# A change to a kernel

A Trainium2 kernel in raw Bass. Each change is traced through the code before it is run; then its result is given, and at the end why.

## The inputs

From the reference program:

~~~python
kernel_name = 'mk_decoder_postln_d2_seqx_r8_1349e8'
~~~

The reference program's inputs, by name, type and shape:

~~~text
x: float32 [4, 256, 256]
ctx_1024: float32 [4, 256, 128]
mask_BxS2_bf1: bool [4, 256]
L0_attn_weight_qkv: float32 [768, 256]
L0_attn_weight_out: float32 [256, 256]
L0_xattn_in_proj_w: float32 [256, 128]
L0_xattn_conv_w: float32 [256, 4]
L0_xattn_conv_b: float32 [256]
L0_xattn_x_proj_w: float32 [40, 256]
L0_xattn_dt_proj_w: float32 [256, 8]
L0_xattn_dt_proj_b: float32 [256]
L0_xattn_A_log: float32 [256, 16]
L0_xattn_D: float32 [256]
L0_ffn_Wr: float32 [256, 8]
L0_ffn_br: float32 [8]
L0_ffn_Wd: float32 [8, 256, 16]
L0_ffn_bd: float32 [8, 16]
L0_ffn_Wu: float32 [8, 16, 256]
L0_ffn_bu: float32 [8, 256]
L1_attn_Wq: float32 [256, 256]
L1_attn_Wk: float32 [256, 256]
L1_attn_Wv: float32 [256, 256]
L1_attn_Wo: float32 [256, 256]
L1_xattn_Wq: float32 [256, 2048]
L1_xattn_Wk: float32 [128, 1024]
L1_xattn_Wv: float32 [128, 1024]
L1_xattn_Wo: float32 [2048, 256]
L1_ffn_Wg: float32 [256, 8]
L1_ffn_W1: float32 [8, 256, 352]
L1_ffn_W3: float32 [8, 256, 352]
L1_ffn_W2: float32 [8, 352, 256]
L1_ffn_sw1: float32 [256, 352]
L1_ffn_sw3: float32 [256, 352]
L1_ffn_sw2: float32 [352, 256]
~~~

## The kernel

This version passes the check below. Parts that the changes do not touch are left out, as marked.

~~~python
from contextlib import ExitStack
import numpy as np
import concourse.bass as bass
from concourse import mybir
F32 = mybir.dt.float32
BF16 = mybir.dt.bfloat16
U32 = mybir.dt.uint32
U8 = mybir.dt.uint8
ALU = mybir.AluOpType
ACT = mybir.ActivationFunctionType
AX = mybir.AxisListType
P = 128
B, S, D = 4, 256, 256
T = B * S
NT = T // P
KD = D // P
HEADS, DH = 16, 16
CTX = 128
DI, DS, DC, DR = 256, 16, 4, 8
E, R = 8, 16
XH, XKV, XD = 16, 8, 128
HID = 352
HC = [(0, 128), (128, 128), (256, 96)]
# ... lines 24 to 34 left out
    def inc(self, step=1):
        self.n += step
        _LAST[:] = [(self.sem, self.n)]
        return self.sem, step
    def nth(self, i, step=1):
        return self.sem, (i + 1) * step
# ... lines 41 to 43 left out
    def inc(self):
        _LAST[:] = [(self.sem, self.value)]
        return self.sem, 1
class Banks:
    def __init__(self, ctx, nc, name, n):
        self.banks = [ctx.enter_context(nc.psum_tensor(f"{name}{i}", [P, 512], F32)) for i in range(n)]
        self.filled = Signal(ctx, nc, f"{name}_filled")
        self.drained = [Signal(ctx, nc, f"{name}{i}_drained") for i in range(n)]
        self.table, self.used = {}, 0
    def take(self, pe, *use):
        i, k = self.used % len(self.banks), self.used // len(self.banks)
        assert use not in self.table
        self.table[use] = (i, k, self.used)
        self.used += 1
        if k:
            pe.wait_ge(self.drained[i].sem, k)
        return self.banks[i]
    def get(self, eng, *use):
        i, _, n = self.table[use]
        eng.wait_ge(*self.filled.nth(n))
        return self.banks[i]
    def full(self, *use):
        return self.filled.nth(self.table[use][2])
    def drain(self, *use):
        i, k, _ = self.table[use]
        return Drained(self.drained[i].sem, k + 1)
    def empty(self, *use):
        i, k, _ = self.table[use]
        return self.drained[i].sem, k + 1
class Engine:
    def __init__(self, eng):
        self.eng, self.passed = eng, {}
    def wait_ge(self, sem, value):
        if self.passed.get(id(sem), 0) < value:
            self.eng.wait_ge(sem, value)
            self.passed[id(sem)] = value
# ... lines 80 to 124 left out
    assert all(next(stage, None) is None for stage in running.values())
def decoder(nc, a, out):
    ctx = ExitStack()
    with ctx:
        def sb(name, shape, dt=F32):
            return ctx.enter_context(nc.sbuf_tensor(name, shape, dt))
        def signal(name):
            return Signal(ctx, nc, name)
        x_tok = sb("x_tok", [P, NT, D])
        ctx_t = sb("ctx_t", [CTX, T])
# ... lines 135 to 141 stand in the diff
        u = sb("u", [P, 2, B, S])
        du = sb("du", [P, 2, B, S])
        silu_z = sb("silu_z", [P, 2, D])
# ... lines 145 to 163 left out
        spread = sb("spread", [E, P])
        rope = sb("rope", [P, 2, 3, 8])
# ... lines 166 to 192 left out
        one, one_again = arena("arena_one", 13872)
        x0_feat = one([KD, T])
        in_pt = one([DI])
        x_pt = one([2, 2 * DS + DR])
        dt_pt = one([DI])[2 * DS:2 * DS + DR, :]
        w_qkv = one([KD, 3 * D])
        x_pad = one([2, S + DC - 1])
        tmp_a = one([2, S])
        tmp_b = one([2, S])
        bcd = one([T])[0:2 * DS + DR, :]
        one_again()
# ... lines 204 to 219 stand in the diff
        w_1 = one([E, KD, HID])
        w_3 = one([E, KD, HID])
        e_gate = one([3 * P])
        e_hid = one([2, 3 * P])
        ws_3 = e_hid.rearrange("p a b -> p (a b)")[:, 0:KD * HID].rearrange("p (k c) -> p k c", k=KD)
        ws_1 = one([KD, HID])
        w_g = one([KD, E])
        tri = one([P], BF16)
        ones = one([P], BF16)
        dump = one([NT])
        ebase = one([E])
        two, two_again = arena("arena_two", 18080)
# ... lines 232 to 274 left out
        psum = Banks(ctx, nc, "psum", 4)
        x_psum = Banks(ctx, nc, "x_psum", 3)
        o_psum = Banks(ctx, nc, "o_psum", 1)
        names = """ld_attn0 ld_ssm ld_const ld_moe0 ld_x ld_rope ld_attn1 ld_xattn ld_w13 ld_w2 ld_shared ld_route
            ld_ws2
            zeroed xd_scattered xd_loaded oe_stored oe_gathered0 oe_gathered1 oe_gathered2 oe_gathered3
            out_stored act_step dve_step
            pool_step pads_clear final_ready u_ready conv_ready size_ready softplus_ready softplus_t
            softplus_w softplus_ln
            delta_ready a_ready a_exp s0_arg s0_exp o0_ready decay_ready decay_used
# ... lines 285 to 291 stand in the diff
        def bc_rows(b):
            return bc_dram[:, :, b, :].rearrange("j n s -> (j n) s")
        def bc_here(k):
# ... lines 295 to 301 left out
        def added(k):
            b, n, who = k // DS, k % DS, ADD[k // DS]
            before = sum(x == who for x in ADD[:b])
            if who == "T":
                return sg["y_added_pe"].nth(before * DS + n)
# ... lines 307 to 313 stand in the diff
        def T2(t, b):
            return t[:, 2 * b:2 * b + 2, :]
        @block.tensor
        def _(eng):
            pe = Engine(eng)
            mm, tr = nc.tensor.matmul, nc.tensor.transpose
            def turn(name, b, tiles, psum=psum):
                ps = psum.take(pe, name, b)
                for k in range(KD):
                    for h in range(2):
                        ins = tr(ps[:, k * S + h * P:k * S + h * P + P], tiles(h, k), ident[:, :])
                ins.then_inc(*psum.filled.inc())
            def project(name, b, feat, w):
# ... lines 327 to 330 left out
                ins.then_inc(*psum.filled.inc())
            def ssm_front(b):
# ... lines 333 to 338 left out
                ins.then_inc(*psum.filled.inc())
# ... lines 340 to 345 left out
                ins.then_inc(*psum.filled.inc())
# ... lines 347 to 352 left out
                ins.then_inc(*psum.filled.inc())
# ... lines 354 to 357 left out
            def qkv0(t):
                for name, c0, c1 in (("qk0", 0, 512), ("v0", 512, 768)):
# ... lines 360 to 363 left out
                    ins.then_inc(*psum.filled.inc())
# ... lines 365 to 379 left out
            def ssm(b):
# ... lines 381 to 395 left out
                ins.then_inc(*psum.filled.inc())
                yield
                yield
            def moe0(b):
# ... lines 400 to 409 left out
                ins.then_inc(*psum.filled.inc())
# ... lines 411 to 413 left out
                ins.then_inc(*psum.filled.inc())
# ... lines 415 to 418 left out
                pe.wait_ge(*sg["w_ready"].nth(b))
# ... lines 420 to 422 left out
                ins.then_inc(*psum.filled.inc())
# ... lines 424 to 426 left out
                ps = psum.take(pe, "spread0", b)
                mm(ps[:, 0:S], spread[:, :], w_e_t[:, :], start=True, stop=True).then_inc(*psum.filled.inc())
# ... lines 429 to 431 left out
                ps = psum.take(pe, "out0", b)
                for h in range(2):
                    mm(ps[:, h * D:(h + 1) * D], h_w[:, h * P:(h + 1) * P], w_u[:, :], start=True, stop=False)
                    ins = mm(ps[:, h * D:(h + 1) * D], w_e_t[:, h * P:(h + 1) * P], b_u[:, :], start=False, stop=True)
                ins.then_inc(*psum.filled.inc())
                yield
                yield
            def attn1(b):
                pe.wait_ge(*sg["x3_ready"].nth(2 * b + 1))
                pe.wait_ge(*loaded("ld_attn1"))
                turn("x3t", b, lambda h, k: x_tok[:, 2 * b + h, k * P:(k + 1) * P])
                yield
                pe.wait_ge(*psum.empty("x3t", b))
                for h in range(2):
                    ps = psum.take(pe, "qk1", b, h)
                    for k in range(KD):
                        ins = mm(ps[:, :], x_feat[:, k, h * P:(h + 1) * P], w_qk1[:, k, :],
                                 start=(k == 0), stop=(k == KD - 1))
                    ins.then_inc(*psum.filled.inc())
# ... lines 451 to 467 stand in the diff
                for g in range(4 + 2):
                    if 1 <= g < 5:
                        c = g - 1
                        pe.wait_ge(*psum.empty("s1a", b, c))
                        ps = psum.take(pe, "pta", b, c)
                        for j in range(4):
# ... lines 474 to 482 stand in the diff
                    if 1 <= g < 5:
                        c = g - 1
                        for i in range(2):
                            pe.wait_ge(*psum.empty("s1b", b, 2 * c + 1))
                            ps = psum.take(pe, "ptb", b, c, i)
                            for j in range(4):
# ... lines 489 to 498 stand in the diff
                        c = g - 2
                        pe.wait_ge(*psum.empty("pta", b, c))
                        pe.wait_ge(*psum.empty("ptb", b, c, 0))
                        pe.wait_ge(*psum.empty("ptb", b, c, 1))
                        ps = psum.take(pe, "ov1", b, c)
                        for j in range(4):
                            h = 4 * c + j
                            o = ps[32 * j:32 * j + 32, 0:S]
                            mm(o, v_aug[:, 0, h, :], p_t0[:, c % 2, j, :], start=True, stop=False)
                            ins = mm(o[:, P:S], v_aug[:, 1, h, :], p_t1[:, c % 2, j, :], start=False, stop=True)
                        ins.then_inc(*psum.filled.inc())
                    yield
                for h in range(2):
# ... lines 512 to 516 left out
                    ins.then_inc(*psum.filled.inc())
# ... lines 518 to 526 left out
            def fold(_):
                pe.wait_ge(*loaded("ld_xattn"))
                for h in range(XH):
# ... lines 530 to 532 left out
                    mm(ps[:, D:2 * D], wx_v[:, h // 2, :], m_o[:, h, :], start=True, stop=True).then_inc(
# ... lines 534 to 536 left out
            def xattn(b):
# ... lines 538 to 544 left out
                for i in range(XH + 5):
                    if i >= 5:
# ... lines 547 to 552 left out
                        ins.then_inc(*(o_psum.filled if h == XH - 1 else sg["ox_used"]).inc())
                    if 4 <= i < XH + 4:
# ... lines 555 to 560 left out
                        ins.then_inc(*x_psum.filled.inc())
                    yield
                    if 1 <= i < XH + 1:
# ... lines 564 to 569 left out
                        ins.then_inc(*x_psum.filled.inc())
                    if 3 <= i < XH + 3:
                        h = i - 3
                        pe.wait_ge(*sg["pn_ready"].nth(2 * (b * XH + h) + 1))
# ... lines 574 to 578 left out
                        ins.then_inc(*x_psum.filled.inc())
                    if i < XH:
# ... lines 581 to 584 left out
                        ins.then_inc(*x_psum.filled.inc())
# ... lines 586 to 600 left out
            def shared_hidden(hf, chunks):
                for c in chunks:
                    c0, m = HC[c]
# ... lines 604 to 663 left out
        def _(eng):
            v = Engine(eng)
            V = nc.vector
            def lk(ins, signal=None):
                ins.then_inc(*(signal or sg["dve_step"]).inc())
                v.wait_ge(*last())
# ... lines 670 to 689 left out
            def add_branch(b, name, *use):
                def get(k):
                    ps = psum.get(v, name, *use)
                    V.tensor_tensor(ln_r[:, k, :, :].rearrange("p a b -> p (a b)"), ps[:, :],
                                    T2(x_tok, b).rearrange("p a b -> p (a b)"),
                                    ALU.add).then_inc(*psum.drain(name, *use).inc())
# ... lines 696 to 772 left out
            def ssm(b):
# ... lines 774 to 776 left out
                for i in range(DS + 3):
                    k = b * DS + i
                    if i >= 4 and ADD[b] == "D":
# ... lines 780 to 787 left out
                        V.tensor_tensor(y_sum[:, :, :],
                                        state[:, (k - 1) % NSTATE, :, :] if i == 4 else y_sum[:, :, :],
                                        state[:, k % NSTATE, :, :], ALU.add).then_inc(*sg["y_added_dve"].inc())
                    if i < DS and DRIVE[b] == "D":
# ... lines 792 to 795 left out
                        V.tensor_tensor(drive[:, k % NB, :, :], du[:, :, b, :],
                                        bc_all[:, k % NBC, 0, :].unsqueeze(1).broadcast_to([P, 2, S]),
                                        ALU.mult).then_inc(*sg["driven_dve"].inc())
                    if 1 <= i <= DS:
# ... lines 800 to 804 left out
                        V.tensor_tensor_scan(state[:, k % NSTATE, :, :].rearrange("p e s -> p (e s)"),
                                             decay[:, k % NB, :, :].rearrange("p e s -> p (e s)"),
                                             drive[:, k % NB, :, :].rearrange("p e s -> p (e s)"),
                                             0.0, ALU.mult, ALU.add).then_inc(*sg["decay_used"].inc())
                    if 2 <= i < DS + 2 and SEEN[b] == "D":
# ... lines 810 to 812 left out
                        V.tensor_tensor(state[:, k % NSTATE, :, :], state[:, k % NSTATE, :, :],
                                        bc_all[:, k % NBC, 1, :].unsqueeze(1).broadcast_to([P, 2, S]),
                                        ALU.mult).then_inc(*sg["seen_dve"].inc())
                    yield
                v.wait_ge(*added(b * DS + DS - 1))
                if b and ADD[b] == "T":
                    v.wait_ge(*psum.full("yt", b - 1))
                for et in range(2):
                    V.scalar_tensor_tensor(y_sum[:, et, :], u[:, et, b, :], ssm_p[:, et, 6:7], y[:, et, :],
                                           ALU.mult, ALU.add).then_inc(*sg["dve_step"].inc())
                v.wait_ge(*last())
                v.wait_ge(*sg["silu_z_ready"].nth(b))
                V.tensor_tensor(y_sum[:, :, :], y_sum[:, :, :], silu_z[:, :, :], ALU.mult).then_inc(
# ... lines 826 to 839 left out
            def moe0(b):
                v.wait_ge(*loaded("ld_moe0"))
                v.wait_ge(*loaded("ld_const"))
                G = [g8[:, i, :, :] for i in range(10)]
                stat = small[:, 8:10]
                if b:
                    v.wait_ge(*psum.full("wt0", b - 1))
# ... lines 847 to 864 left out
                lk(V.tensor_tensor(G[9], G[8], stat.unsqueeze(2).broadcast_to([P, 2, E]), ALU.mult), sg["w_ready"])
# ... lines 866 to 872 left out
                ps = psum.get(v, "spread0", b)
                lk(V.tensor_tensor(h_w[:, :], h_relu[:, :], ps[:, 0:S], ALU.mult), psum.drain("spread0", b))
# ... lines 875 to 879 left out
                yield
            def attn1(b):
                yield
# ... lines 883 to 912 stand in the diff
                        v.wait_ge(*psum.empty("s1b", b if g >= 2 else b - 1, 2 * ((g - 2) % 4) + 1))
                    ps = psum.get(v, "s1a", b, g)
                    V.tensor_reduce(neg_max[:, g % 2, 0:4], ps[:, :].rearrange("p (h k) -> p h k", h=4),
                                    AX.X, ALU.max, negate=True).then_inc(*sg["max_ready"].inc())
                    yield
                    for i in range(2):
                        ps = psum.get(v, "s1b", b, 2 * g + i)
# ... lines 920 to 927 stand in the diff
                for h in range(2):
                    ps = psum.get(v, "on1", b, h)[:, :].rearrange("p (h c) -> p h c", h=HEADS)
                    if b and not h:
                        v.wait_ge(*psum.full("o1t", b - 1))
                    lk(V.reciprocal(o_den[:, h, :], ps[:, :, DH]))
                    lk(V.tensor_tensor(o_norm[:, h, :].rearrange("p (h d) -> p h d", h=HEADS), ps[:, :, 0:DH],
                                       o_den[:, h, :].unsqueeze(2).broadcast_to([P, HEADS, DH]), ALU.mult),
# ... lines 935 to 944 left out
            def xattn(b):
# ... lines 946 to 951 left out
                for i in range(XH + 5):
                    if 2 <= i < XH + 2:
                        h = i - 2
                        j = h % NX
                        v.wait_ge(*sg["sexp_ready"].nth(2 * (b * XH + h) + 1))
                        V.reciprocal(x_inv[:, j, :], x_sum[:, j, :]).then_inc(*sg["xinv_ready"].inc())
                    yield
                    if 1 <= i < XH + 1:
# ... lines 960 to 962 left out
                        if h >= NX:
                            v.wait_ge(*x_psum.full("pxt", b, h - NX))
                        for qt in range(2):
                            V.tensor_tensor_reduce(px[:, j, qt, :], ps[:, qt * S:(qt + 1) * S], mask_add[:, b, :],
                                                   -XSCALE, 3e38, ALU.add, ALU.min, x_nmax[:, j, qt:qt + 1]
                                                   ).then_inc(
                                                       *(x_psum.drain("sx", b, h) if qt else sg["dve_step"]).inc())
                    yield
                def get(k):
                    ps = o_psum.get(v, "ox", b)
                    V.scalar_tensor_tensor(ln_r[:, k, :, :].rearrange("p a b -> p (a b)"), ps[:, :],
                                           mask_any[:, b:b + 1], T2(x_tok, b).rearrange("p a b -> p (a b)"),
                                           ALU.mult, ALU.add).then_inc(*o_psum.drain("ox", b).inc())
# ... lines 976 to 981 left out
            v.wait_ge(*loaded("ld_route"))
# ... lines 983 to 1045 left out
            for b in range(B + 1):
                if b < B:
                    def get(k):
                        v.wait_ge(*sg[f"oe_gathered{b}"].nth(1, 16))
                        for h in range(2):
                            t = 2 * b + h
                            V.scalar_tensor_tensor(ln_r[:, k, h, :], og[:, t, :], Q1[3][:, t:t + 1], x_tok[:, t, :],
                                                   ALU.mult, ALU.add).then_inc(*sg["dve_step"].inc())
# ... lines 1054 to 1057 left out
        def _(eng):
            act = Engine(eng)
            A = nc.scalar.activation
            def copy(dst, src, signal=None):
                return A(dst, src, ACT.Copy).then_inc(*(signal or sg["act_step"]).inc())
            def drain(dst, name, *use, cut=512, ring=psum):
                ps = ring.get(act, name, *use)
                src = ps[:, 0:cut]
                if len(dst.shape) == 3:
                    src = src.rearrange("p (a b) -> p a b", a=dst.shape[1])
                elif len(dst.shape) == 4:
                    src = src.rearrange("p (a b c) -> p a b c", a=dst.shape[1], b=dst.shape[2])
                return copy(dst, src, ring.drain(name, *use))
            act.wait_ge(*loaded("ld_ssm"))
            A(ssm_p[:, :, 7:23], ssm_p[:, :, 7:23], ACT.Exp).then_inc(*sg["a_exp"].inc())
            act.wait_ge(*sg["pads_clear"].nth(0))
            def ssm_front(b):
# ... lines 1075 to 1078 left out
                for et in range(2):
                    act.wait_ge(*sg["conv_ready"].nth(2 * b + et))
                    A(u[:, et, b, :], tmp_a[:, et, :], ACT.Silu).then_inc(*sg["u_ready"].inc())
                yield
                copy(bcd[:, b * S:(b + 1) * S], psum.get(act, "bc", b)[0:2 * DS + DR, 0:S], psum.drain("bc", b))
# ... lines 1084 to 1089 left out
                for et in range(2):
                    A(tmp_a[:, et, :], ps[:, et * S:(et + 1) * S], ACT.Abs, bias=ssm_p[:, et, 5:6]).then_inc(
                        *sg["size_ready"].inc())
                act.wait_ge(*last())
                A(tmp_b, tmp_a, ACT.Exp, scale=-1.0).then_inc(*sg["softplus_t"].inc())
# ... lines 1095 to 1097 left out
                A(du[:, :, b, :], tmp_a, ACT.Ln).then_inc(*sg["softplus_ln"].inc())
                yield
                if b == B - 1:
                    act.wait_ge(*psum.full("v0", NT - 1))
# ... lines 1102 to 1104 left out
                    for dst, name in ((w_qk1, "w_qk1"), (w_v1, "w_v1"), (w_o1, "w_o1")):
                        nc.scalar.dma_start(dst, a[name]).then_inc(*sg["ld_attn1"].inc(16))
                yield
            def attn0(b):
                for i in range(4):
# ... lines 1110 to 1112 left out
                    if i == 2:
                        act.wait_ge(*sg["s0_arg"].nth(b))
                        A(s0[:, :, :, 0:b + 1], s0[:, :, :, 0:b + 1], ACT.Exp,
                          scale=float(DH) ** -0.5).then_inc(*sg["s0_exp"].inc())
                    yield
                if b:
                    act.wait_ge(*psum.full("proj0", b - 1))
# ... lines 1120 to 1122 left out
            def ssm(b):
                act.wait_ge(*sg["a_ready"].nth(0))
                act.wait_ge(*sg["decay_clear"].nth(0))
                act.wait_ge(*sg["delta_ready"].nth(b))
                for n in range(DS + 2):
                    k = b * DS + n
                    if n < DS:
                        if k >= NB:
                            act.wait_ge(*sg["decay_used"].nth(k - NB))
                        for et in range(2):
                            A(decay[:, k % NB, et, 1:], delta[:, et, b, 1:], ACT.Exp,
                              scale=a_neg[:, et, n:n + 1]).then_inc(*sg["decay_ready"].inc())
# ... lines 1135 to 1138 left out
                A(silu_z[:, :, :], T2(x_tok, b), ACT.Silu).then_inc(*sg["silu_z_ready"].inc())
                for _ in range(5):
                    yield
            def moe0(b):
                drain(x_feat[:, :, :], "x2t", b)
                yield
                act.wait_ge(*sg["gate_arg"].nth(b))
                A(g8[:, 1, :, :], g8[:, 0, :, :], ACT.Exp).then_inc(*sg["gate_exp"].inc())
                ps = psum.get(act, "hid0", b)
                A(h_relu[:, :], ps[:, 0:S], ACT.Relu, bias=b_d[:, 0:1]).then_inc(*psum.drain("hid0", b).inc())
                for _ in range(STEPS["moe0"] - 1):
                    yield
            def attn1(b):
                act.wait_ge(*psum.full("hid0", b))
                drain(x_feat[:, :, :], "x3t", b)
                yield
                ps = psum.get(act, "v1", b)
                act.wait_ge(*sg["ones_ready"].nth(0))
                if b:
                    act.wait_ge(*psum.full("ov1", b - 1, 3))
                for h in range(2):
# ... lines 1160 to 1169 stand in the diff
                    if 1 <= g < 5:
                        c = g - 1
                        if c >= 2:
                            act.wait_ge(*psum.full("ov1", b, c - 2))
                        drain(p_t0[:, c % 2, :, 0:P], "pta", b, c)
                    if g < 4:
                        if g >= 2:
                            act.wait_ge(*psum.full("ptb", b, g - 2, 1))
                        act.wait_ge(*sg["max_ready"].nth(3 * (4 * b + g)))
                        ps = psum.get(act, "s1a", b, g)
                        for j in range(4):
                            ins = A(p_qk[:, g % 2, j, :], ps[:, j * P:(j + 1) * P], ACT.Exp,
                                    bias=neg_max[:, g % 2, j:j + 1])
                            ins.then_inc(*(psum.drain("s1a", b, g) if j == 3 else sg["act_step"]).inc())
                    yield
                    if 1 <= g < 5:
                        drain(p_t0[:, c % 2, :, P:S], "ptb", b, c, 0)
                        drain(p_t1[:, c % 2, :, :], "ptb", b, c, 1)
                    if g < 4:
                        for i in range(2):
                            act.wait_ge(*sg["max_ready"].nth(3 * (4 * b + g) + 1 + i))
                            ps = psum.get(act, "s1b", b, 2 * g + i)
                            for j in range(2):
                                k = 2 * i + j
                                A(p_qk[:, g % 2, 4 + 2 * k:6 + 2 * k, :].rearrange("p a b -> p (a b)"),
                                  ps[:, j * S:(j + 1) * S],
                                  ACT.Exp, bias=neg_max[:, g % 2, 4 + k:5 + k]).then_inc(
                                      *(psum.drain("s1b", b, 2 * g + i) if j else sg["act_step"]).inc())
                    if g >= 2:
                        drain(o_heads[:, g - 2, :], "ov1", b, g - 2, cut=S)
                    yield
                yield
                drain(o_feat, "o1t", b)
                yield
                yield
                yield
            def fold(_):
                for h in range(XH):
                    ps = x_psum.get(act, "fold", h)
# ... lines 1209 to 1212 left out
            def xattn(b):
                drain(xx_feat[:, :, :], "x4t", b, ring=x_psum)
                yield
                for i in range(XH + 5):
# ... lines 1217 to 1222 left out
                    if 2 <= i < XH + 2:
                        h = i - 2
                        j = h % NX
                        act.wait_ge(*sg["xinv_ready"].nth(b * XH + h))
                        for qt in range(2):
                            A(px[:, j, qt, :], px[:, j, qt, :], ACT.Copy,
                              scale=x_inv[:, j, qt:qt + 1]).then_inc(*sg["pn_ready"].inc())
                    if 3 <= i < XH + 3:
                        h = i - 3
                        if h >= 2:
                            act.wait_ge(*x_psum.full("pvx", b, h - 2))
                        drain(px_t[:, h % 2, :, :], "pxt", b, h, ring=x_psum)
                    if i < XH:
                        if i >= 2:
                            act.wait_ge(*x_psum.full("sx", b, i - 2))
                        drain(qx_feat[:, i % 2, :], "qx", b, i, cut=S, ring=x_psum)
                    if 1 <= i < XH + 1:
# ... lines 1240 to 1242 left out
                        for qt in range(2):
                            A(px[:, j, qt, :], px[:, j, qt, :], ACT.Exp, bias=x_nmax[:, j, qt:qt + 1], scale=-1.0,
                              accum_out=x_sum[:, j, qt:qt + 1]).then_inc(*sg["sexp_ready"].inc())
# ... lines 1246 to 1248 left out
            def shared(hf, chunks):
                for c in chunks:
                    m = HC[c][1]
                    ps = x_psum.get(act, "sh1", hf, c)
                    if hf:
                        act.wait_ge(*psum.full("sh2", 0, 2))
                    A(hs[0:m, c, :], ps[0:m, :], ACT.Silu).then_inc(*x_psum.drain("sh1", hf, c).inc())
# ... lines 1256 to 1263 left out
            A(r8[:, 1, :, :], r8[:, 0, :, :], ACT.Exp).then_inc(*sg["route_exp"].inc())
# ... lines 1265 to 1268 left out
            for e in range(E):
# ... lines 1270 to 1272 left out
                A(e_gate[:, 0:2 * P], ps[:, 0:2 * P], ACT.Silu).then_inc(*sg["act_step"].inc())
                A(e_gate[0:96, 2 * P:3 * P], ps[0:96, 2 * P:3 * P], ACT.Silu).then_inc(*psum.drain("e1", e).inc())
# ... lines 1275 to 1278 left out
        def _(eng):
            pool = Engine(eng)
            G = nc.gpsimd
            G.memset(x_pad[:, :, 0:DC - 1], 0.0).then_inc(*sg["pool_step"].inc())
            G.memset(half_neg[:, :], -0.5).then_inc(*sg["pool_step"].inc())
            G.memset(small[:, :], 0.0).then_inc(*sg["pads_clear"].inc())
            pool.wait_ge(*last())
            norms = [0]
            def root(k=0):
# ... lines 1288 to 1290 left out
                G.tensor_tensor(ln_rs[:, k, :], ln_var[:, k, :], half_neg[:, :], ALU.pow).then_inc(
                    *sg["rstd_ready"].inc())
            G.memset(decay[:, :, :, 0:1], 0.0).then_inc(*sg["decay_clear"].inc())
            def ssm_front(b):
# ... lines 1295 to 1297 left out
                G.tensor_tensor(du[:, :, b, :], delta[:, :, b, :], u[:, :, b, :], ALU.mult).then_inc(
# ... lines 1299 to 1307 left out
            def ssm(b):
                pool.wait_ge(*sg["delta_ready"].nth(b))
                for i in range(DS + 3):
                    k = b * DS + i
                    if i < DS and DRIVE[b] == "P":
# ... lines 1313 to 1315 left out
                        G.tensor_tensor(drive[:, k % NB, :, :], du[:, :, b, :],
                                        bc_all[:, k % NBC, 0, :].unsqueeze(1).broadcast_to([P, 2, S]),
                                        ALU.mult).then_inc(*sg["driven_pool"].inc())
                    if 2 <= i < DS + 2 and SEEN[b] == "P":
# ... lines 1320 to 1322 left out
                        G.tensor_tensor(state[:, k % NSTATE, :, :], state[:, k % NSTATE, :, :],
                                        bc_all[:, k % NBC, 1, :].unsqueeze(1).broadcast_to([P, 2, S]),
                                        ALU.mult).then_inc(*sg["seen_pool"].inc())
                    if i >= 4 and ADD[b] == "P":
                        k = b * DS + i - 3
                        pool.wait_ge(*seen(k))
                        if i == 4:
                            pool.wait_ge(*seen(k - 1))
                            if b:
                                pool.wait_ge(*psum.full("yt", b - 1))
                        else:
                            pool.wait_ge(*added(k - 1))
                        G.tensor_tensor(y_sum[:, :, :],
                                        state[:, (k - 1) % NSTATE, :, :] if i == 4 else y_sum[:, :, :],
                                        state[:, k % NSTATE, :, :], ALU.add).then_inc(*sg["y_added_pool"].inc())
# ... lines 1338 to 1349 left out
            def attn1(b):
                if not b:
                    pool.wait_ge(*psum.full("v0", NT - 1))
# ... lines 1353 to 1358 stand in the diff
                for _ in range(STEPS["attn1"] - 2):
                    yield
                root()
# ... lines 1362 to 1390 left out
        def _(eng):
            sp = Engine(eng)
            def load(dst, src, name):
                eng.dma_start(dst, src).then_inc(*sg[name].inc(16))
# ... lines 1395 to 1413 left out
            load(spread[:, :], a["spread"], "ld_moe0")
            load(m_q.rearrange("p h k d -> p h (k d)"), a["wx_q"], "ld_xattn")
            load(wx_k, a["wx_k"], "ld_xattn")
# ... lines 1417 to 1423 stand in the diff
            def load_bc(b):
                sp.wait_ge(*sg[f"bc_stored{b}"].nth(0, 16))
                for n in range(DS):
# ... lines 1427 to 1450 left out
            load(ws_2, a["ws_2"], "ld_ws2")
            load(w_2, a["w_2"], "ld_w2")
# ... lines 1453 to 1456 left out
                load(oe_dram[e * P:(e + 1) * P, :], oe[:, e, :], "oe_stored")
            for t in range(NT):
                sp.wait_ge(*sg["final_ready"].nth(t))
# ... lines 1460 to 1466 stand in the diff
    i = np.arange(P)
    c = {"ident": np.eye(P, dtype=np.float32), "ident_bf": np.eye(P).astype(bf)}
    c["mask_qk"] = np.where(i[None, :] > i[:, None], NEG, 0.0).astype(bf)
    c["eid_rev"] = np.tile(np.arange(E, 0, -1, dtype=np.float32), (P, 1))
    c["spread"] = (np.arange(P)[None, :] // R == np.arange(E)[:, None]).astype(np.float32)
    freq = (1.0 / 10000.0 ** (np.arange(0, DH, 2, dtype=np.float32) / DH)).astype(np.float32)
# ... lines 1473 to 1479 stand in the diff
    c["ebase"] = np.tile(np.arange(E, dtype=np.float32) * CAP - 1, (P, 1))
    c["zeros"] = np.zeros((T, D), np.float32)
    return c
def kernel(**inputs):
    import concourse.bacc as bacc
    from concourse.bass_utils import run_bass_kernel_spmd as run
    w = {k: np.asarray(x) for k, x in inputs.items()}
    def tiles(m, p=P):
# ... lines 1488 to 1528 left out
~~~

## The check

Each version is built for the chip and then run in the instruction-level simulator with its race detector on. The run must end, and the outputs must be finite and agree with the reference within bounds. A version can fail by a data race, a semaphore race, a deadlock, NaN or inf, wrong values, a read of memory that it has not written, or a refusal by the build. The simulator fills memory that was never written with NaN and refuses most reads of bytes that still belong to an earlier tile.

## Change 1, to the kernel above

~~~diff
--- before.py
+++ after.py
@@ -135,7 +135,6 @@
         ident = sb("ident", [P, P])
         ident_bf = sb("ident_bf", [P, P], BF16)
         mask_qk = sb("mask_qk", [P, P], BF16)
-        head_of = sb("head_of", [P, 8])
         small = sb("small", [P, 64])
         eid_rev = sb("eid_rev", [P, E])
         delta = sb("delta", [P, 2, B, S])
@@ -204,16 +203,16 @@
         w_qk1 = one([KD, 2 * D])
         w_v1 = one([KD, D])
         w_o1 = one([KD, D])
-        qk_rot = one([2, 2 * D])
+        qk_rot = one([2, 4 * D])
         rot_b = one([2 * D])
-        q_feat = one([KD, S])
-        k_feat = one([KD, S])
-        k_head = one([2, 4, S])
+        q_feat = one([4, S])
+        k_feat = one([4, S])
         p_qk = one([2, 12, P])
         p_t0 = one([2, 4, S])
         p_t1 = one([2, 4, P])
         v_aug = one([2, HEADS, 32])
-        o_heads, o_norm, o_feat = qk_rot.rearrange("p a (b s) -> p (a b) s", b=2), k_feat, q_feat
+        o_heads = qk_rot[:, 0, :].rearrange("p (b s) -> p b s", b=4)
+        o_norm, o_feat = k_feat[:, 0:KD, :], q_feat[:, 0:KD, :]
         neg_max = one([2, 8])
         o_den = one([2, HEADS])
         one_again()
@@ -285,7 +284,7 @@
             bc_stored0 bc_stored1 bc_stored2 bc_stored3 ld_mask ld_ctx driven_dve driven_pool seen_dve seen_pool y_added_dve y_added_pool y_added_pe
             silu_z_ready
             y_ready x1_ready x2_ready x3_ready x4_ready x5_ready var_ready rstd_ready gate_arg gate_exp
-            w_ready qk_ready khead_ready max_ready ones_ready decay_clear xinv_ready sexp_ready pn_ready
+            w_ready qk_ready pads_zeroed max_ready ones_ready decay_clear xinv_ready sexp_ready pn_ready
             ox_used route_arg route_exp oh_ready slots_ready""".split()
         sg = {n: signal(n) for n in names}
         bc_loaded = [signal(f"bc_loaded{i}") for i in range(NBC)]
@@ -307,7 +306,7 @@
             return sg["y_added_" + NAMES[who]].nth(before * (DS - 1) + max(n - 1, 0))
         block = ctx.enter_context(nc.Block())
         loads = dict(ld_ssm=5, ld_attn0=3, ld_const=4, ld_x=1, ld_moe0=7, ld_xattn=4, ld_mask=1, ld_ctx=1,
-                     ld_rope=2, ld_attn1=3, ld_w13=2, ld_w2=1, ld_shared=2, ld_route=5, ld_ws2=1)
+                     ld_rope=1, ld_attn1=3, ld_w13=2, ld_w2=1, ld_shared=2, ld_route=5, ld_ws2=1)
         def loaded(name):
             return sg[name].sem, 16 * loads[name]
         qkv0_steps = {0: ((0, 1), (), (), ()), 1: ((2, 3), (4, 5), (6,), (7,)), 2: ((), ) * 4, 3: ((), ) * 4}
@@ -451,17 +450,20 @@
                 project("v1", b, lambda h, k: x_feat[:, k, h * P:(h + 1) * P], w_v1)
                 yield
                 pe.wait_ge(*sg["qk_ready"].nth(2 * b + 1))
-                for name, c0 in (("q1t", 0), ("k1t", D)):
-                    ps = psum.take(pe, name, b)
-                    for k in range(KD):
-                        for h in range(2):
-                            ins = tr(ps[:, k * S + h * P:k * S + (h + 1) * P],
-                                     qk_rot[:, h, c0 + k * P:c0 + (k + 1) * P], ident[:, :])
-                    ins.then_inc(*psum.filled.inc())
-                yield
-                yield
-                yield
-                pe.wait_ge(*psum.empty("q1t", b))
+                pe.wait_ge(*sg["pads_zeroed"].nth(0))
+                for name, c0 in (("q1t", 0), ("k1t", 2 * D)):
+                    for m in range(2):
+                        ps = psum.take(pe, name, b, m)
+                        for g in range(2):
+                            for h in range(2):
+                                ins = tr(ps[:, g * S + h * P:g * S + (h + 1) * P],
+                                         qk_rot[:, h, c0 + (2 * m + g) * P:c0 + (2 * m + g + 1) * P], ident[:, :])
+                        ins.then_inc(*psum.filled.inc())
+                yield
+                yield
+                yield
+                pe.wait_ge(*psum.empty("q1t", b, 1))
+                pe.wait_ge(*psum.empty("k1t", b, 1))
                 pe.wait_ge(*psum.empty("v1", b))
                 pe.wait_ge(*sg["ones_ready"].nth(0))
                 causal = mask_qk[:, :].unsqueeze(1)
@@ -474,9 +476,11 @@
                             ins = tr(ps[:, j * P:(j + 1) * P], p_qk[:, c % 2, j, :], ident[:, :])
                         ins.then_inc(*psum.filled.inc())
                     if g < 4:
-                        pe.wait_ge(*sg["khead_ready"].nth(b * HEADS + 4 * g + 3))
                         ps = psum.take(pe, "s1a", b, g)
-                        mm(ps[:, :], q_feat[:, g // 2, 0:P], k_head[:, g % 2, :, 0:P], start=True, stop=False)
+                        for j in range(4):
+                            rows = slice(32 * j, 32 * j + DH)
+                            mm(ps[:, j * P:(j + 1) * P], q_feat[rows, g, 0:P], k_feat[rows, g, 0:P],
+                               start=True, stop=False)
                         mm(ps[:, :], ident_bf[:, :], causal.broadcast_to([P, 4, P]),
                            start=False, stop=True).then_inc(*psum.filled.inc())
                     yield
@@ -489,10 +493,13 @@
                                 ins = tr(ps[:, j * P:(j + 1) * P], p_qk[:, c % 2, 4 + 2 * j + i, :], ident[:, :])
                             ins.then_inc(*psum.filled.inc())
                     if g < 4:
-                        for i in range(2):
-                            ps = psum.take(pe, "s1b", b, 2 * g + i)
-                            mm(ps[:, :], q_feat[:, g // 2, P:S], k_head[:, g % 2, 2 * i:2 * i + 2, :],
-                               start=True, stop=False)
+                        pair = [psum.take(pe, "s1b", b, 2 * g + i) for i in range(2)]
+                        for j in range(2):
+                            for i in range(2):
+                                rows = slice(32 * (2 * i + j), 32 * (2 * i + j) + DH)
+                                mm(pair[i][:, j * S:(j + 1) * S], q_feat[rows, g, P:S], k_feat[rows, g, :],
+                                   start=True, stop=False)
+                        for ps in pair:
                             mm(ps[:, :].rearrange("p (h k) -> p h k", h=2)[:, :, P:S], ident_bf[:, :],
                                causal.broadcast_to([P, 2, P]), start=False, stop=True).then_inc(*psum.filled.inc())
                     if g >= 2:
@@ -883,30 +890,20 @@
                 v.wait_ge(*loaded("ld_rope"))
                 for h in range(2):
                     ps = psum.get(v, "qk1", b, h)[:, :].rearrange("p (g i c) -> p g i c", i=8, c=2)
-                    dst = qk_rot[:, h, :].rearrange("p (g i c) -> p g i c", i=8, c=2)
+                    both = qk_rot[:, h, :].rearrange("p (g z) -> p g z", z=2 * DH)[:, :, 0:DH]
+                    dst = both.rearrange("p g (i c) -> p g i c", c=2)
                     tb = rot_b.rearrange("p (g i c) -> p g i c", i=8, c=2)
                     cos, nsin, sin = (rope[:, h, i, :].unsqueeze(1).broadcast_to([P, 32, 8]) for i in range(3))
                     if b and not h:
-                        v.wait_ge(*psum.full("k1t", b - 1))
+                        v.wait_ge(*psum.full("k1t", b - 1, 1))
                     V.tensor_tensor(dst[:, :, :, 0], ps[:, :, :, 0], cos, ALU.mult).then_inc(*sg["dve_step"].inc())
                     V.tensor_tensor(dst[:, :, :, 1], ps[:, :, :, 1], cos, ALU.mult).then_inc(*sg["dve_step"].inc())
                     V.tensor_tensor(tb[:, :, :, 0], ps[:, :, :, 1], nsin, ALU.mult).then_inc(*sg["dve_step"].inc())
                     lk(V.tensor_tensor(tb[:, :, :, 1], ps[:, :, :, 0], sin, ALU.mult), psum.drain("qk1", b, h))
-                    lk(V.tensor_tensor(qk_rot[:, h, :], qk_rot[:, h, :], rot_b, ALU.add), sg["qk_ready"])
-                yield
-                yield
-                v.wait_ge(*psum.empty("k1t", b))
-                def keys(g):
-                    for j in range(4):
-                        if g >= 2 or b:
-                            v.wait_ge(*psum.full("s1b", b if g >= 2 else b - 1, 2 * ((g - 2) % 4) + 1))
-                        h = 4 * g + j
-                        V.tensor_scalar(k_head[:, g % 2, j, :], k_feat[:, h // 8, :],
-                                        head_of[:, h % 8:h % 8 + 1], None,
-                                        ALU.mult).then_inc(*sg["khead_ready"].inc())
-                keys(0)
-                yield
-                keys(1)
+                    lk(V.tensor_tensor(both, both, rot_b.rearrange("p (g d) -> p g d", d=DH), ALU.add), sg["qk_ready"])
+                yield
+                yield
+                yield
                 yield
                 for g in range(4):
                     if g >= 2 or b:
@@ -920,8 +917,6 @@
                         V.tensor_reduce(neg_max[:, g % 2, 4 + 2 * i:6 + 2 * i],
                                         ps[:, :].rearrange("p (h k) -> p h k", h=2),
                                         AX.X, ALU.max, negate=True).then_inc(*sg["max_ready"].inc())
-                    if g < 2:
-                        keys(g + 2)
                     yield
                 for _ in range(4):
                     yield
@@ -1160,10 +1155,12 @@
                     A(v_aug[:, h, :, 0:DH], ps[:, h * D:(h + 1) * D].rearrange("p (h d) -> p h d", h=HEADS),
                       ACT.Copy).then_inc(*(psum.drain("v1", b) if h else sg["act_step"]).inc())
                 yield
-                ps = psum.get(act, "q1t", b)
-                A(q_feat, ps[:, :].rearrange("p (k s) -> p k s", k=KD), ACT.Copy,
-                  scale=float(DH) ** -0.5).then_inc(*psum.drain("q1t", b).inc())
-                drain(k_feat, "k1t", b)
+                for m in range(2):
+                    ps = psum.get(act, "q1t", b, m)
+                    A(q_feat[:, 2 * m:2 * m + 2, :], ps[:, :].rearrange("p (k s) -> p k s", k=2), ACT.Copy,
+                      scale=float(DH) ** -0.5).then_inc(*psum.drain("q1t", b, m).inc())
+                for m in range(2):
+                    drain(k_feat[:, 2 * m:2 * m + 2, :], "k1t", b, m)
                 for _ in range(3):
                     yield
                 for g in range(4 + 2):
@@ -1353,6 +1350,8 @@
                     pool.wait_ge(*sg["delta_ready"].nth(B - 1))
                     for i in range(B):
                         pool.wait_ge(*sg[f"bc_stored{i}"].nth(0, 16))
+                    G.memset(qk_rot.rearrange("p h (g z) -> p (h g) z", z=2 * DH)[:, :, DH:], 0.0).then_inc(
+                        *sg["pads_zeroed"].inc())
                     G.memset(v_aug[:, :, :, DH:], 0.0).then_inc(*sg["pool_step"].inc())
                     pool.wait_ge(*last())
                     G.memset(v_aug[:, :, :, DH:DH + 1], 1.0).then_inc(*sg["ones_ready"].inc())
@@ -1417,7 +1416,6 @@
             load(wx_v, a["wx_v"], "ld_xattn")
             load(m_o, a["wx_o"], "ld_xattn")
             load(rope[:, :, :, :], a["rope"], "ld_rope")
-            load(head_of[:, :], a["head_of"], "ld_rope")
             load(xd_dram[0:T, :], a["zeros"], "zeroed")
             sp.wait_ge(*psum.empty("bc", 0))
             load(bc_rows(0), bcd[0:2 * DS, 0:S], "bc_stored0")
@@ -1460,7 +1458,7 @@
                 load(out[t * P:(t + 1) * P, :], x_tok[:, t, :], "out_stored")
             sp.wait_ge(*sg["out_stored"].nth(NT - 1, 16))
             assert all(sg[n].n == 16 * k for n, k in loads.items())
-_SHAPE_CONSTANTS = ("ident", "ident_bf", "mask_qk", "eid_rev", "spread", "rope", "head_of",
+_SHAPE_CONSTANTS = ("ident", "ident_bf", "mask_qk", "eid_rev", "spread", "rope",
                     "tri", "ones", "dump", "ebase", "zeros")
 def shape_constants():
     bf = mybir.dt.np(BF16)
@@ -1473,7 +1471,6 @@
     ang = np.outer(np.arange(S, dtype=np.float32), freq).astype(np.float32)
     r = np.stack([np.cos(ang), -np.sin(ang), np.sin(ang)], 1).astype(np.float32)
     c["rope"] = np.ascontiguousarray(r.reshape(2, P, 3, 8).transpose(1, 0, 2, 3))
-    c["head_of"] = (i[:, None] // DH == np.arange(8)[None, :]).astype(np.float32)
     c["tri"] = (i[:, None] <= i[None, :]).astype(bf)
     c["ones"] = np.ones((P, P)).astype(bf)
     c["dump"] = (T + np.arange(NT)[None, :] * P + i[:, None]).astype(np.float32)
~~~

### Trace

**Step 1. Hunks in order.**
- `head_of` loses its tile, its load and its constant.
- In arena one, `qk_rot` grows to [2,1024] and `q_feat` and `k_feat` to [4,256]. `k_head` goes. `o_heads` aliases `qk_rot[:,0,:]`, and `o_norm` and `o_feat` alias parts of `k_feat` and `q_feat`.
- Signal `khead_ready` becomes `pads_zeroed`.
- `ld_rope` goes 2 to 1.
- PE: four transpose banks replace two, with new waits. s1a becomes four matmuls with K=16 plus the mask. s1b becomes two per bank plus the mask.
- DVE: rotation goes into 16-of-32 groups and `keys` is removed.
- ACT: two drains each for q1t and k1t.
- Pool: memset of the pads of `qk_rot`.
- SP and host: the load and the constant are removed.

**Step 2. Does the arena still fit 13872?** Elements: 1024+512+512+2048+512+1024+1024+3072+2048+1024+1024+16+32 = 13872. Before: 1024+512+512+1024+512+512+512+2048+3072+2048+1024+1024+16+32 = 13872. The growth of 1024+512+512 equals the 2048 of `k_head`. The space is exact.

**Step 3. Do the moved buffers hit earlier users of the arena?** First layout: x0_feat 0-2048, in_pt to 2304, x_pt to 2384, dt_pt to 2640, w_qkv to 4176, x_pad to 4694, tmp_a to 5206, tmp_b to 5718, bcd to 6742. New: qk_rot 2048-4096, rot_b to 4608, q_feat to 5632, k_feat to 6656.
ACT now writes `k_feat` over `bcd`, which stores to DRAM read. ACT passes `act.wait_ge(*sg["ones_ready"].nth(0))` first, and Pool signals that only after `pool.wait_ge(*sg[f"bc_stored{i}"].nth(0, 16))` for all four. The Pool memset over w_qkv follows `psum.full("v0", NT - 1)` and `delta_ready` B-1. DVE writes `qk_rot` after a qk1 fill, later on PE than the qkv0 reads. The x_pad readers are in omitted lines; nothing printed contradicts the order there.

**Step 4. Rotation shapes.** `both` is [P,32,16] with group pitch 32 and `dst` is [P,32,8,2]. `ps` is 512 = 32·8·2, and `rot_b` as "(g d)" is 32·16. All match. The first four operations are followed by `lk`, whose wait on the drain comes after them in DVE order, as before, and the final add increments `qk_ready`. Q has groups 0-15 at columns 0-511, K has groups 16-31 from 512, and `c0` is 0 or 2·D = 512. For m=1, g=1, k1t reads 512+3·128 = 896 to 1024, which is in bounds.

**Step 5. Are the pads defined, and do they stay harmless?** Pool writes columns 16-31 of all 64 groups once. PE waits `pads_zeroed` before the transposes. For b=1, `o_heads` of b=0 has filled the pads with h=0 with finite data. These end in feature rows 16-31 of each 32. The score matmuls read `rows = slice(32 * j, 32 * j + DH)`, rows 0-15 of each, so the stale pads never enter a product. Pool and DVE write disjoint bytes of `qk_rot`.

**Step 6. Reuse of `qk_rot` and the feature tiles.** DVE at b=1 waits `psum.full("k1t", b - 1, 1)` and qk1 of b=1, which PE fills after it has read `o_heads`. ACT writes `o_heads` only after an ov1 fill, later than k1t. `o_norm` lies in `k_feat` planes 0 and 1. It is written after on1 is full, and PE fills on1 after all score reads. These close.

**Step 7. Bank ring.** PE takes q1t 0, q1t 1, k1t 0, k1t 1 in its third step, which is all four banks. ACT drains them in the same order in its third step; v1 was drained in its second. PE then waits `empty("q1t", b, 1)` and `empty("k1t", b, 1)`. The last index covers index 0 on the in-order ACT queue. What other stages hold in those banks stands in omitted scheduler lines. Within `attn1` there is no cycle. The `pads_zeroed` wait depends on Pool's first attn1 step, which needs nothing PE does later.

**Step 8. Removed waits.** `khead_ready` also covered the k1t drain, now replaced by the direct `empty` wait. No remaining printed line names `khead_ready` or `head_of`. One rope load gives 16 = 16·1, so the final assertion on `loads` holds.

**Step 9. s1a, g=0, bank by bank.** The old code had one whole-bank `start=True`, then the mask. Now four matmuls with `start=True` write columns 0-127, 128-255, 256-383 and 384-511 of one bank on all 128 partitions. What do the written-bits hold when the mask arrives?
The Trainium skill's PSUM page says that a first matmul clears the bits of the whole 2 KiB bank in every quadrant it touches, and that a later matmul without the flag adds where a bit is set and overwrites where it is clear.
- j=0: bits set on 0-127.
- j=1: clears all, sets 128-255.
- j=2: clears all, sets 256-383.
- j=3: clears all, leaves only 384-511.

Then `mm(ps[:, :], ident_bf[:, :], causal.broadcast_to([P, 4, P]), start=False, ...)` adds for j=3 only. For j=0, 1 and 2 it overwrites the scores with 0 or NEG. The group for j=0 was still open (`stop=False`) when j=1 cleared its bits. The same happens at g=1, g=2 and g=3, and for every b.

**Step 10. s1b.** For `pair[0]`, j=0 sets columns 0-255, then j=1 clears the bank and sets 256-511. The mask addresses `[:, :, P:S]`, columns 128-255 and 384-511. Columns 128-255 have clear bits and are overwritten; 384-511 are added. `pair[1]` behaves alike. So half the heads lose their scores against the second half of the keys.
By contrast, `out0` finishes column range h=0 (start, then add) before h=1 starts, and ov1 uses separate quadrants 32·j. Neither relies on surviving bits as s1a does.

**Step 11. Does that become NaN?** The masked row has at least one 0 on the diagonal, so `neg_max` is finite, Exp gives 1 or 0, and the denominator is positive. Three of four heads get uniform causal weights for the first 128 queries. By that page's rule for the bits, the result is finite and far from softmax of q·k.

**Step 12. A second hazard.** The four s1a matmuls have K=16 at partitions 0, 32, 64 and 96, so they sit in different row tiles and write one bank with nothing between them. The same PSUM page says that different row tiles writing one bank × quadrant at once raise a collision. s1b alternates banks but returns to the same bank two matmuls later. Whether the check's simulator models this between two PE instructions is not shown by the code. It is the main rival outcome.

**Step 13. Weighing.** Layout, reuse, pads, shapes and counts close. The lost written-bits are certain on every schedule and at every g and b, and on the chip they give finite wrong attention. The row-tile bank conflict is possible if the detector tracks it. The forecast is wrong values, first introduced at s1a with g=0 and b=0.

Verdict before the run: it gives wrong values (chance of passing: 12 in 100).

### Result

The version failed with a data race.

~~~text
PsumBankConflict: PSUM bank conflict (core 0): PE WRITE(psum1) and the earlier PE WRITE(psum1) both use PSUM bank 1, partitions 0-31, and nothing orders them: the earlier instruction is PE instruction #194 and engine PE is only synchronized with PE instructions through #189. PSUM collision: two Tensor Engine matmuls from different row tiles (stationary operands at SBUF partitions 0 and 32, tiling mode 32x128) write the same PSUM bank quadrant (partitions 0-127 and 0-127) without ordering. The PE array runs different row tiles of one tiling mode concurrently; on trn2 this is NRT error 1004 (PSUM_COLLISION) at 4 or more fp32 columns per matmul and silently wrong sums at 1-2 columns.
Prior Instruction I-345 :  PE Matmult wait:S[ones_ready]>=1 out=[dt.float32@psum1_set:[[512, 128], [1, 128]]] in=[dt.float32@arena_one_set+5632:[[13872, 16], [1, 128]], dt.float32@arena_one_set+4608:[[13872, 16], [1, 128]]] start_tensor_calc=True stop_tensor_calc=False tile_size=(32, 128) tile_position=(0, 0) 
Current Instruction I-346 :  PE Matmult out=[dt.float32@psum1_set+128:[[512, 128], [1, 128]]] in=[dt.float32@arena_one_set+449536:[[13872, 16], [1, 128]], dt.float32@arena_one_set+448512:[[13872, 16], [1, 128]]] start_tensor_calc=True stop_tensor_calc=False tile_size=(32, 128) tile_position=(32, 0) 
~~~

## Trying a fix

Step 12 found it: I-345 and I-346 are s1a's heads j=0 and 1, stationary at partitions 0 and 32, both writing psum1, with PE synchronized only through #189. s1b repeats the slip. Steps 9 and 10 add lost bits; each bank needs one start and ordered heads.

~~~diff
--- before.py
+++ after.py
@@ -285,5 +285,5 @@
             silu_z_ready
             y_ready x1_ready x2_ready x3_ready x4_ready x5_ready var_ready rstd_ready gate_arg gate_exp
-            w_ready qk_ready pads_zeroed max_ready ones_ready decay_clear xinv_ready sexp_ready pn_ready
+            w_ready qk_ready pads_zeroed head_done max_ready ones_ready decay_clear xinv_ready sexp_ready pn_ready
             ox_used route_arg route_exp oh_ready slots_ready""".split()
         sg = {n: signal(n) for n in names}
@@ -481,5 +481,6 @@
                             rows = slice(32 * j, 32 * j + DH)
                             mm(ps[:, j * P:(j + 1) * P], q_feat[rows, g, 0:P], k_feat[rows, g, 0:P],
-                               start=True, stop=False)
+                               start=(j == 0), stop=False).then_inc(*sg["head_done"].inc())
+                            pe.wait_ge(*last())
                         mm(ps[:, :], ident_bf[:, :], causal.broadcast_to([P, 4, P]),
                            start=False, stop=True).then_inc(*psum.filled.inc())
@@ -499,5 +500,6 @@
                                 rows = slice(32 * (2 * i + j), 32 * (2 * i + j) + DH)
                                 mm(pair[i][:, j * S:(j + 1) * S], q_feat[rows, g, P:S], k_feat[rows, g, :],
-                                   start=True, stop=False)
+                                   start=(j == 0), stop=False).then_inc(*sg["head_done"].inc())
+                            pe.wait_ge(*last())
                         for ps in pair:
                             mm(ps[:, :].rearrange("p (h k) -> p h k", h=2)[:, :, P:S], ident_bf[:, :],
~~~

Each head matmul completes before another row tile writes its bank, and the mask follows the last wait. Only j=0 clears a bank, so later heads overwrite clear columns, keep the earlier bits, and the mask adds to all the scores that it covers. One more semaphore is used, and head_done reaches 128, counted only by PE. Taking both s1b banks before filling either might close a cycle through the left-out scheduler lines, but printed attention drains do not, so passing is likely. Chance of passing: 84 in 100.

The patched version passed the check.

The patched version passed, so ordered heads and one clearing start per bank together satisfy the check; neither part was tested alone, and it was not run on a chip. The patch cures the fault and keeps the K=16 scores without `k_head`. It gives up overlap between the heads of one bank, and in s1b also between the two `j` rounds. The wait after the last round, before each mask matmul, goes beyond the order that the message asks for. The forecast's cycle through left-out lines was a guess; the run ended without one. No other printed place needs mending.

## Why change 1 failed

The deciding rule, in both the message and the Trainium skill's PSUM page: different row tiles of one tiling mode may not write one bank × quadrant at once, and one PE queue does not order them for the bank. The page measured error 1004 at four or more fp32 columns, so a chip would meet the fault too. Before the change, one matmul over all 128 partitions filled each score bank, with one start, so no second row tile and no second clearing existed.

The trace in hindsight. Step 12 found the fault, then left it open with "Whether the check's simulator models this between two PE instructions is not shown by the code". The check counts a PSUM bank conflict as a data race, and the page that the step cited gives this pair as a measured error. Step 13 then ranked it "possible if the detector tracks it". Even on program order the ranking fails: the j=0 and j=1 matmuls come before the mask matmul of step 9, so the conflict is met before any score is overwritten.

The second fault, the cleared written-bits of steps 9 and 10, follows from the same page, but its effect was not run alone because the check stopped earlier. The patched version does not have it: with `start=(j == 0)`, later heads overwrite clear columns without clearing the bank, and the mask adds to all the scores that it covers.

To carry over. When one full-K matmul is split into small-K matmuls at partitions 32·j, check that different row tiles never write one PSUM bank × quadrant without ordering. Then check that no `start=True` falls inside another open group of that bank × quadrant.
